# A change to a kernel

A Trainium2 kernel in raw Bass. Each change is traced through the code before it is run; then its result is given, and at the end why.

## The inputs

The reference program's inputs, by name, type and shape:

~~~text
x: float32 [32, 128, 128]
ctx_1024: float32 [32, 77, 128]
fside_Bx16xSxS2_0: float32 [32, 16, 128, 77]
mask_BxS2_bf1: bool [32, 77]
L0_attn_Wq: float32 [128, 128]
L0_attn_bq: float32 [128]
L0_attn_Wk: float32 [128, 128]
L0_attn_bk: float32 [128]
L0_attn_Wv: float32 [128, 128]
L0_attn_bv: float32 [128]
L0_xattn_Wq: float32 [128, 128]
L0_xattn_bq: float32 [128]
L0_xattn_Wkv: float32 [128, 256]
L0_xattn_bkv: float32 [256]
L0_xattn_Wp: float32 [128, 128]
L0_xattn_bp: float32 [128]
L0_ffn_gate_w: float32 [8, 128]
L0_ffn_wg: float32 [8, 64, 128]
L0_ffn_wu: float32 [8, 64, 128]
L0_ffn_wd: float32 [8, 128, 64]
L0_ffn_sg: float32 [64, 128]
L0_ffn_su: float32 [64, 128]
L0_ffn_sd: float32 [128, 64]
L1_attn_norm_w: float32 [128]
L1_attn_norm_b: float32 [128]
L1_attn_qkv_w: float32 [3072, 128]
L1_attn_out_w: float32 [128, 1024]
L1_xattn_ln_gamma: float32 [128]
L1_xattn_ln_beta: float32 [128]
L1_xattn_w_q: float32 [128, 1024]
L1_xattn_w_kv: float32 [128, 2048]
L1_xattn_w_out: float32 [1024, 128]
L1_xattn_b_out: float32 [128]
L1_xattn_gate: float32 [1]
L1_ffn_ln1_w: float32 [128]
L1_ffn_ln1_b: float32 [128]
L1_ffn_w1: float32 [512, 128]
L1_ffn_b1: float32 [512]
L1_ffn_ln2_w: float32 [512]
L1_ffn_ln2_b: float32 [512]
L1_ffn_w2: float32 [128, 512]
L1_ffn_b2: float32 [128]
L2_attn_Wq: float32 [128, 128]
L2_attn_bq: float32 [128]
L2_attn_Wk: float32 [128, 128]
L2_attn_bk: float32 [128]
L2_attn_Wv: float32 [128, 128]
L2_attn_bv: float32 [128]
L2_attn_Wo: float32 [128, 128]
L2_attn_bo: float32 [128]
L2_xattn_wq_w: float32 [128, 128]
L2_xattn_wk_w: float32 [128, 128]
L2_xattn_wv_w: float32 [128, 128]
L2_xattn_proj_w: float32 [128, 128]
L2_xattn_proj_b: float32 [128]
L2_ffn_w_router: float32 [128, 8]
L2_ffn_w1: float32 [8, 128, 512]
L2_ffn_w2: float32 [8, 256, 128]
L3_attn_Wq: float32 [128, 1024]
L3_attn_Wk: float32 [128, 1024]
L3_attn_Wv: float32 [128, 1024]
L3_attn_Wo: float32 [1024, 128]
L3_attn_bo: float32 [128]
L3_xattn_Wq1: float32 [8, 128, 16]
L3_xattn_Wk1: float32 [8, 128, 16]
L3_xattn_Wv1: float32 [8, 128, 16]
L3_xattn_Wo1: float32 [128, 128]
L3_xattn_Wq2: float32 [8, 128, 16]
L3_xattn_Wk2: float32 [8, 128, 16]
L3_xattn_Wv2: float32 [8, 128, 16]
L3_xattn_Wo2: float32 [128, 128]
L3_xattn_E1: float32 [64, 128]
L3_xattn_D1: float32 [128, 64]
L3_xattn_E2: float32 [64, 128]
L3_xattn_D2: float32 [128, 64]
L3_xattn_g1: float32 [128]
L3_xattn_b1: float32 [128]
L3_xattn_g2: float32 [128]
L3_xattn_b2: float32 [128]
L3_xattn_g3: float32 [128]
L3_xattn_b3: float32 [128]
L3_ffn_w_gate: float32 [512, 128]
L3_ffn_w_up: float32 [512, 128]
L3_ffn_w_down: float32 [128, 512]
~~~

## The kernel

This version passes the check below. Parts that the changes do not touch are left out, as marked.

~~~python
from contextlib import ExitStack, contextmanager
import concourse.bass as bass
from concourse import mybir
P = 128
D = 128
B = 32
T = 128
S2 = 77
G = 4
LANES = 2
LOOPS = B // (G * LANES)
EPS = 1e-5
# ... lines 13 to 33 left out
    def sb(self, name, shape, dt=F32):
        return self.ctx.enter_context(self.nc.sbuf_tensor(name, shape, dt))
# ... lines 36 to 42 left out
        self.core, self.nc, self.name = core, core.nc, name
# ... lines 44 to 46 left out
    def sb(self, name, shape, dt=F32):
        return self.ctx.enter_context(self.nc.sbuf_tensor(f"{self.name}_{name}", shape, dt))
    def ps(self, name, shape, dt=F32):
        return self.ctx.enter_context(self.nc.psum_tensor(f"{self.name}_{name}", shape, dt))
    def sem(self, name):
        self.sems.append(self.nc.alloc_semaphore(f"{self.name}_{name}"))
        return self.sems[-1]
# ... lines 54 to 60 left out
    def __init__(self, st, g=G, turned=True):
        self.st, self.nc, self.core, self.g = st, st.nc, st.core, g
        self.xg = st.sb("xg", [P, LANES, g, D])
        self.xT = st.sb("xT", [P, LANES, g * T]) if turned else None
# ... lines 65 to 72 left out
        self.xT_ready = st.sem("xT_ready")
# ... lines 74 to 82 left out
    def pe_turn(self, pe, p, n, ps):
        pe.wait_ge(self.x_copied, n)
        for b in range(self.g):
            last = pe.transpose(ps[:, b * T:(b + 1) * T], self.xg[:, p, b, :], self.core.ident[:, :])
        last.then_inc(self.x_turned, 1)
    def act_turned(self, act, p, n, ps):
        act.wait_ge(self.x_turned, n)
        act.activation(self.xT[:, p, :], ps[:, 0:self.g * T], ACT.Copy).then_inc(self.xT_ready, 1)
    def dve_credit(self, dve):
        dve.sem_inc(self.x_written, LANES)
    def dve_stats(self, dve, p, n, y, ready, count):
        dve.wait_ge(ready, count)
        dve.wait_ge(self.x_copied, n)
        dve.tensor_tensor(self.r[:, p], y, self.xg[:, p], ALU.add).then_inc(self.sum_ready, 1)
        self.dve_moments(dve, p, n)
# ... lines 98 to 107 left out
    def pool_rstd(self, pool, p, n):
        pool.wait_ge(self.var_ready, n)
        pool.tensor_tensor(self.ve[:, p, :], self.mv[:, p, :, 1], self.core.eps[:, 0:self.g], ALU.add).then_inc(self.eps_added, 1)
        pool.wait_ge(self.eps_added, n)
        pool.tensor_tensor(self.rstd[:, p, :], self.ve[:, p, :], self.core.mhalf[:, 0:self.g],
                           ALU.pow).then_inc(self.rstd_ready, 1)
    def dve_write(self, dve, i, p, n):
        dve.wait_ge(self.rstd_ready, n)
        at = i * (self.g * LANES) + p * self.g
        for b in range(self.g):
            out = self.core.x[:, bass.ds(at + b, 1), :]
            last = dve.tensor_scalar(out.rearrange("p a d -> p (a d)"), self.r[:, p, b, :], self.mv[:, p, b, 0:1],
                                     self.rstd[:, p, b:b + 1], ALU.subtract, ALU.mult)
        last.then_inc(self.x_written, 1)
def quantized_attention(core):
    nc = core.nc
    with Stage(core, "l0a") as st:
        res = Residual(st)
# ... lines 126 to 143 left out
        a_turned, aT_ready, y_done = st.sem("a_turned"), st.sem("aT_ready"), st.sem("y_done")
# ... lines 145 to 247 left out
HEADS = 16
# ... lines 249 to 263 left out
def small_head_attention(core, name, bq, bk, bv, bp, masked, biased):
# ... lines 265 to 267 left out
    with Stage(core, name) as st:
        wq, wk, wv, wp = (core.w[f"{name}_{k}"] for k in ("wq", "wk", "wv", "wp"))
        bank = [[st.ps(f"bank{p}{c}", [P, 512]) for c in range(4)] for p in range(LANES)]
        KB, TURN, Y, Q, PV, RT = 3, 3, 3, 2, 0, 1
        SCORE_BANK = [1, 2, 0]
        xg, xT, xb = st.sb("xg", [P, LANES, D]), st.sb("xT", [P, LANES, T]), st.sb("xb", [P, LANES, 1, D])
        cT = st.sb("cT", [P, LANES, S2])
# ... lines 275 to 284 left out
        x_copied, x_turned, xT_ready, xb_ready = st.sem("x_copied"), st.sem("x_turned"), st.sem("xT_ready"), st.sem("xb_ready")
        c_copied, k_done, kT_ready = st.sem("c_copied"), st.sem("k_done"), st.sem("kT_ready")
        spread, q_done, v_ready, q_ready = st.sem("spread"), st.sem("q_done"), st.sem("v_ready"), st.sem("q_ready")
        scores_done, top_ready, shifted, exped = st.sem("scores_done"), st.sem("top_ready"), st.sem("shifted"), st.sem("exped")
        e_turned, eT_ready, o_done, inverted = st.sem("e_turned"), st.sem("eT_ready"), st.sem("o_done"), st.sem("inverted")
        summed, summed_inv, oT_ready, y_done = st.sem("summed"), st.sem("summed_inv"), st.sem("oT_ready"), st.sem("y_done")
        r_turned, rT_ready = st.sem("r_turned"), st.sem("rT_ready")
        y_ready, sum_ready, x_written = st.sem("y_ready"), st.sem("sum_ready"), st.sem("x_written")
# ... lines 293 to 301 left out
        with nc.Block() as block:
# ... lines 303 to 364 left out
            def _(pe):
# ... lines 366 to 418 left out
                def output(u, p):
# ... lines 420 to 518 left out
                def add(u, p):
                    dve.wait_ge(xb_ready, count(u))
                    dve.wait_ge(y_ready, count(u))
                    dve.tensor_tensor(r[:, p], y[:, p], xb[:, p], ALU.add).then_inc(sum_ready, 1)
                    dve.wait_ge(sum_ready, count(u))
                    n2.dve_moments(dve, p, count(u), r[:, p])
# ... lines 525 to 544 left out
def mixture(core, name, router, chunks, outputs, over_all):
    nc = core.nc
    E, K = 8, 2
    NC, NY = len(chunks), len(outputs)
    with Stage(core, name) as st:
        res = Residual(st)
        pa = [st.ps(f"pa{p}", [P, 512]) for p in range(LANES)]
        py = [st.ps(f"py{p}", [P, 512]) for p in range(LANES)]
# ... lines 553 to 564 left out
        hidden_done, silu_ready, h_ready = [st.sem(f"hidden_done{p}") for p in range(LANES)], [st.sem(f"silu_ready{p}") for p in range(LANES)], [st.sem(f"h_ready{p}") for p in range(LANES)]
        y_done, added = [st.sem(f"y_done{p}") for p in range(LANES)], [st.sem(f"added{p}") for p in range(LANES)]
# ... lines 567 to 575 left out
        with nc.Block() as block:
            @block.gpsimd
            def _(pool):
# ... lines 579 to 581 left out
                def body(i, first, last):
                    if first:
                        copy(0, 0)
                        copy(0, 1)
                    for p in range(LANES):
                        if not first:
                            res.pool_rstd(pool, p, group(i - 1, p))
                    for p in range(LANES):
                        if not last:
                            pool.wait_ge(added[p], i * (NY - 1) + 1)
                            copy(i + 1, p)
                    for p in range(LANES):
                        if last:
                            res.pool_rstd(pool, p, group(i, p))
                iterations(pool, body)
            @block.tensor
            def _(pe):
# ... lines 599 to 634 left out
                def body(i, first, last):
# ... lines 636 to 655 left out
            def _(act):
# ... lines 657 to 660 left out
                def body(i, first, last):
                    if first:
                        head(0)
                    for c, (_, _, m) in enumerate(chunks):
                        for p in range(LANES):
                            act.wait_ge(hidden_done[p], i * NC + c + 1)
                            act.activation(sg[0:m, p, :], pg[p][0:m, :], ACT.Silu).then_inc(silu_ready[p], 1)
                        if c == 0:
                            for p in range(LANES):
                                act.wait_ge(lowered, group(i, p))
                                act.activation(ex[:, p], ex[:, p], ACT.Exp).then_inc(exped, 1)
                    if not last:
                        head(i + 1)
                iterations(act, body)
            @block.vector
            def _(dve):
# ... lines 677 to 731 left out
                def body(i, first, last):
# ... lines 733 to 766 left out
HD = 64
# ... lines 768 to 777 left out
def wide_head_attention(core, name, wq, wk, wv, wo, kind, norm, bias_row, gate):
# ... lines 779 to 782 left out
    st = core.stage
    bank = [[st.ps(f"bank{p}{c}", [P, 512]) for c in range(4)] for p in range(2)]
    TURN, Q, KB, V, Y, OT = 2, (3, 0), (1, 2), (3, 0), 1, (3, 0)
    xg, xT = st.sb("xg", [P, 2, D]), st.sb("xT", [P, 2, T])
# ... lines 787 to 790 left out
    if kind == "cross":
        cT = st.sb("cT", [P, 2, S2])
        c_copied = st.sem("c_copied")
    qk = [st.sb("qT", [P, 2, 8, T]), st.sb("kT", [P, 2, 8, 2, T if not soft else K])]
    whole, padded = qk
# ... lines 796 to 803 left out
    x_copied, x_turned, xT_ready = st.sem("x_copied"), st.sem("x_turned"), st.sem("xT_ready")
# ... lines 805 to 808 left out
    o_ready, o_turned, oT_ready, y_done = st.sem("o_ready"), st.sem("o_turned"), st.sem("oT_ready"), st.sem("y_done")
    y_ready, sum_ready, x_written = st.sem("y_ready"), st.sem("sum_ready"), st.sem("x_written")
# ... lines 811 to 813 left out
    with nc.Block() as block:
# ... lines 815 to 839 left out
        def _(pe):
# ... lines 841 to 897 left out
            def output(t, p):
# ... lines 899 to 928 left out
        def _(act):
# ... lines 930 to 966 left out
            def output(t, p):
# ... lines 968 to 989 left out
        def _(dve):
# ... lines 991 to 1038 left out
            def normalize(t, p):
                for c, (h0, h1) in enumerate(SUMMED):
                    heads = bank[p][c][:, 0:(h1 - h0) * (HD + 1)].rearrange("p (h d) -> p h d", d=HD + 1)
# ... lines 1042 to 1074 left out
def ternary_rows(core, st, w_qkv, w_out):
    nc = core.nc
    NB = 24
    part, mean, inv = st.sb("wpart", [P, NB + 1]), st.sb("wmean", [P, NB + 1]), st.sb("winv", [P, NB + 1])
# ... lines 1079 to 1125 left out
        core.stage = st
# ... lines 1127 to 1134 left out
        core.stage = st
# ... lines 1136 to 1146 left out
        core.stage = st
        w = core.w
        wide_head_attention(core, "l3a", w["l3a_wq"], w["l3a_wk"], w["l3a_wv"], w["l3a_wo"], "linear", None, "bo3", None)
class Norm:
    def __init__(self, st, name, g):
        self.core, self.g = st.core, g
# ... lines 1153 to 1168 left out
    def dve_stats(self, dve, p, src):
        for b in range(self.g):
            last = dve.bn_stats(self.bn[:, p, b, :], src[:, b, :])
        last.then_inc(self.bn_ready, 1)
# ... lines 1173 to 1182 left out
    def pool_rstd(self, pool, p, n):
        pool.wait_ge(self.var_ready, n)
        pool.tensor_tensor(self.ve[:, p, :], self.mv[:, p, :, 1], self.core.eps[:, 0:self.g], ALU.add
                           ).then_inc(self.eps_added, 1)
        pool.wait_ge(self.eps_added, n)
        pool.tensor_tensor(self.rstd[:, p, :], self.ve[:, p, :], self.core.mhalf[:, 0:self.g], ALU.pow
                           ).then_inc(self.rstd_ready, 1)
# ... lines 1190 to 1234 left out
def ternary_weights(core, st, group, pairs):
    nc = core.nc
    k = len(pairs)
    part, mean, inv = st.sb("wpart", [P, k]), st.sb("wmean", [P, k]), st.sb("winv", [P, k])
# ... lines 1239 to 1265 left out
def quantized_gelu_mlp(core):
    nc = core.nc
    g, H, C = 1, 512, 4
    with Stage(core, "l1f") as st:
# ... lines 1270 to 1273 left out
        wide = core.wide
# ... lines 1275 to 1279 left out
        py = [st.ps(f"py{p}", [P, 512]) for p in range(LANES)]
# ... lines 1281 to 1286 left out
        a_turned, aT_ready, h_done, h_biased = st.sem("a_turned"), st.sem("aT_ready"), st.sem("h_done"), st.sem("h_biased")
        gelu_ready = st.sem("gelu_ready")
        h_turned, hT_ready, y_done = st.sem("h_turned"), st.sem("hT_ready"), st.sem("y_done")
        sum_ready, x_written = st.sem("sum_ready"), st.sem("x_written")
        with nc.Block() as block:
# ... lines 1292 to 1331 left out
            def _(act):
                def slot(t, p, at, pair):
# ... lines 1334 to 1340 left out
                    if exists(at, 1):
                        act.wait_ge(a_turned, count(t + 1))
                        act.activation(aT[:, o, :], pa[o][:, 0:T], ACT.Copy).then_inc(aT_ready, 1)
                skewed_slots(act, slot, 2, 3)
            @block.vector
            def _(dve):
                core.wait_load(dve, "const")
                core.wait_load(dve, "wide")
                def slot(t, p, at, pair):
# ... lines 1350 to 1353 left out
                    if exists(at, 0):
                        dve.wait_ge(f1_ready, count(t))
                        dve.wait_ge(h_done, count(t))
# ... lines 1357 to 1374 left out
                    if exists(at, -2):
                        dve.wait_ge(f2_ready, count(t - 2))
                        dve.wait_ge(xb_ready, count(t - 2))
                        dve.wait_ge(y_done, count(t - 2))
# ... lines 1379 to 1414 left out
def kernelized_attention(core):
    nc = core.nc
    hd, HW = D // HEADS, D + HEADS
    with Stage(core, "l2a") as st:
        res = Residual(st)
# ... lines 1420 to 1427 left out
        den, y, yT = st.sb("den", [P, LANES, G * HEADS]), st.sb("y", [P, LANES, 512]), st.sb("yT", [P, LANES, 512])
# ... lines 1429 to 1431 left out
        den_ready, inverted, y_ready = st.sem("den_ready"), st.sem("inverted"), st.sem("y_ready")
        y_turned, yT_ready, y_done = st.sem("y_turned"), st.sem("yT_ready"), st.sem("y_done")
        with nc.Block() as block:
# ... lines 1435 to 1443 left out
            def _(pe):
                core.wait_load(pe, "const")
                core.wait_load(pe, "l2a")
                with pe.Fori(0, LOOPS) as i:
                    for p in range(LANES):
                        res.pe_turn(pe, p, i * LANES + p + 1, pa[p])
                    for p in range(LANES):
                        pe.wait_ge(res.xT_ready, i * LANES + p + 1)
# ... lines 1452 to 1477 left out
                    for p in range(LANES):
                        pe.wait_ge(y_ready, i * LANES + p + 1)
# ... lines 1480 to 1483 left out
                    for p in range(LANES):
                        pe.wait_ge(yT_ready, i * LANES + p + 1)
# ... lines 1486 to 1488 left out
                        core.add_bias(pe, pv[p][:, :], "bo2", G).then_inc(y_done, 1)
            @block.scalar
            def _(act):
                core.wait_load(act, "const")
                with act.Fori(0, LOOPS) as i:
                    for p in range(LANES):
                        res.act_turned(act, p, i * LANES + p + 1, pa[p])
                    for p in range(LANES):
                        act.wait_ge(proj_done, (i * LANES + p) * 3 + 3)
                        act.activation(v[:, p, :], pv[p][:, :], ACT.Copy).then_inc(v_ready, 1)
# ... lines 1499 to 1502 left out
                    for p in range(LANES):
                        act.wait_ge(q_turned, i * LANES + p + 1)
                        act.activation(eqT[:, p, :], pa[p][:, :], ACT.Copy).then_inc(qT_ready, 1)
                    for p in range(LANES):
                        act.wait_ge(y_turned, i * LANES + p + 1)
                        act.activation(yT[:, p, :], pk[p][:, :], ACT.Copy).then_inc(yT_ready, 1)
            @block.vector
            def _(dve):
# ... lines 1511 to 1514 left out
                with dve.Fori(0, LOOPS) as i:
                    for p in range(LANES):
# ... lines 1517 to 1519 left out
                        for k, (e, ps) in enumerate(((eq, pq), (ek, pk))):
                            dve.wait_ge(top_ready, (i * LANES + p) * 2 + k + 1)
                            dve.tensor_tensor(by_head(e[:, p, :]), by_head(ps[p][:, :]),
                                              top[:, p, k, :].unsqueeze(2).to_broadcast([P, G * HEADS, hd]), ALU.subtract
                                              ).then_inc(shifted, 1)
                    for p in range(LANES):
                        dve.wait_ge(kv_done, (i * LANES + p) * 4 + 4)
                        dve.tensor_tensor(kv[:, p, :, 0:D], pk[p][:, :].rearrange("p (g d) -> p g d", g=G),
                                          core.mask_blk8.unsqueeze(1).to_broadcast([P, G, D]), ALU.mult)
                        dve.tensor_tensor(kv[:, p, :, D:HW], pv[p][:, 0:G].unsqueeze(2).to_broadcast([P, G, HEADS]),
                                          core.mask_h8.unsqueeze(1).to_broadcast([P, G, HEADS]), ALU.mult).then_inc(kv_ready, 1)
                    for p in range(LANES):
# ... lines 1532 to 1537 left out
                        dve.tensor_tensor(by_head(y[:, p, :]), by_head(pq[p][:, :]),
                                          den[:, p, :].unsqueeze(2).to_broadcast([P, G * HEADS, hd]), ALU.mult).then_inc(y_ready, 1)
                    for p in range(LANES):
                        res.dve_stats(dve, p, i * LANES + p + 1, pv[p][:, :].rearrange("p (g d) -> p g d", g=G),
                                      y_done, i * LANES + p + 1)
                    for p in range(LANES):
                        res.dve_write(dve, i, p, i * LANES + p + 1)
class FactorHeads:
    H, E, R = 8, 16, 8
    def __init__(self, core, st, name, bank, wq, wk, wv, wo, masked, keys):
        self.core, self.bank, self.masked, self.K = core, bank, masked, keys
# ... lines 1549 to 1564 left out
        self.v_ready = st.sem(f"{name}_v_ready")
        self.a_done = st.sem(f"{name}_a_done")
        self.a_ready = st.sem(f"{name}_a_ready")
        self.q_turned = st.sem(f"{name}_q_turned")
# ... lines 1569 to 1576 stand in the diff
    def pe_project(self, pe, p, n, xT, src):
        core, K = self.core, self.K
        for out, w, x, rows in ((1, self.wq, xT, T), (2, self.wk, src, K), (3, self.wv, src, K)):
            for b in range(G):
                last = pe.matmul(self.bank[p][out][0:rows, b * D:(b + 1) * D], x[:, p, b * rows:(b + 1) * rows], w[:, :],
                                 start=(b == 0), stop=True, skip_group_check=True)
        last.then_inc(self.proj_done, 1)
    def pe_factor(self, pe, p, n):
        pe.wait_ge(self.k_ready, n)
        pe.wait_ge(self.v_ready, n)
        for b in range(G):
            at = slice(b * D, (b + 1) * D)
            last = pe.matmul(self.bank[p][2][:, at], self.k[0:self.K, p, at], self.v[0:self.K, p, at], start=True, stop=True)
        last.then_inc(self.a_done, 1)
        pe.wait_ge(self.q_ready, n)
        for b in range(G):
            at = slice(b * D, (b + 1) * D)
            last = pe.transpose(self.bank[p][1][:, at], self.q[:, p, at], self.core.ident)
        last.then_inc(self.q_turned, 1)
    def pe_heads(self, pe, p, n):
        pe.wait_ge(self.a_ready, n)
        pe.wait_ge(self.qT_ready, n)
        for b in range(G):
            at = slice(b * D, (b + 1) * D)
# ... lines 1601 to 1611 stand in the diff
    def act_exp(self, act, p, n):
        act.wait_ge(self.q_low, n)
        act.activation(self.q[:, p, :], self.q[:, p, :], ACT.Exp, scale=0.5).then_inc(self.q_exp, 1)
        act.wait_ge(self.k_low, n)
        act.activation(self.k[0:self.K, p, :], self.k[0:self.K, p, :], ACT.Exp, scale=0.5).then_inc(self.k_exp, 1)
    def act_turned(self, act, p, n):
        act.wait_ge(self.q_turned, n)
        act.activation(self.qT[:, p, :], self.bank[p][1][:, :], ACT.Copy).then_inc(self.qT_ready, 1)
    def act_heads(self, act, p, n):
        act.wait_ge(self.b_done, n)
        act.activation(self.bT[:, p, :], self.bank[p][3][:, :], ACT.Copy).then_inc(self.bT_ready, 1)
    def by_head(self, ap):
        return ap.rearrange("p (h e) -> p h e", e=self.E)
    def dve_low(self, dve, p, n):
        GH = G * self.H
        dve.wait_ge(self.proj_done, n)
        q_src = self.bank[p][1][:, :]
        if self.masked:
            dve.tensor_tensor(self.by_head(self.q[:, p, :]), self.by_head(q_src),
                              self.core.diag_mask.unsqueeze(1).to_broadcast([P, GH, self.E]), ALU.add).then_inc(self.q_masked, 1)
            dve.wait_ge(self.q_masked, n)
            q_src = self.q[:, p, :]
        K = self.K
        dve.tensor_reduce(self.top[:, p, 0, :], self.by_head(q_src), AX.X, ALU.max).then_inc(self.q_top, 1)
        dve.tensor_reduce(self.top[0:K, p, 1, :], self.by_head(self.bank[p][2][0:K, :]), AX.X, ALU.max).then_inc(self.k_top, 1)
        dve.wait_ge(self.q_top, n)
        dve.tensor_tensor(self.by_head(self.q[:, p, :]), self.by_head(q_src),
                          self.top[:, p, 0, :].unsqueeze(2).to_broadcast([P, GH, self.E]), ALU.subtract).then_inc(self.q_low, 1)
        dve.wait_ge(self.k_top, n)
        dve.tensor_tensor(self.by_head(self.k[0:K, p, :]), self.by_head(self.bank[p][2][0:K, :]),
                          self.top[0:K, p, 1, :].unsqueeze(2).to_broadcast([K, GH, self.E]), ALU.subtract).then_inc(self.k_low, 1)
    def dve_normalize(self, dve, p, n):
        GH = G * self.H
        for j, (t, rows, exped, summed, inverted, ready) in enumerate((
                (self.k, self.K, self.k_exp, self.k_sum, self.k_inv, self.k_ready),
                (self.q, P, self.q_exp, self.q_sum, self.q_inv, self.q_ready))):
            tot = self.tot[0:rows, p, j, :]
            dve.wait_ge(exped, n)
            dve.tensor_reduce(tot, self.by_head(t[0:rows, p, :]), AX.X, ALU.add).then_inc(summed, 1)
            dve.wait_ge(summed, n)
            dve.reciprocal(tot, tot).then_inc(inverted, 1)
            dve.wait_ge(inverted, n)
            dve.tensor_tensor(self.by_head(t[0:rows, p, :]), self.by_head(t[0:rows, p, :]),
                              tot.unsqueeze(2).to_broadcast([rows, GH, self.E]), ALU.mult).then_inc(ready, 1)
    def dve_factor(self, dve, p, n):
        dve.wait_ge(self.a_done, n)
        dve.tensor_tensor(self.am[:, p, :].rearrange("p (g d) -> p g d", g=G), self.bank[p][2][:, :].rearrange("p (g d) -> p g d", g=G),
                          self.core.mask_blk16.unsqueeze(1).to_broadcast([P, G, D]), ALU.mult).then_inc(self.a_ready, 1)
# ... lines 1660 to 1671 stand in the diff
    with Stage(core, "l3x") as st:
        res = Residual(st)
        w = core.w
        bank = [[st.ps(f"bank{p}{c}", [P, 512]) for c in range(4)] for p in range(LANES)]
        def flat(name):
            return st.sb(name, [P, LANES, 512])
        m1 = FactorHeads(core, st, "m1", bank, w["l3x_wq1"], w["l3x_wk1"], w["l3x_wv1"], w["l3x_wo1"], True, T)
        m2 = FactorHeads(core, st, "m2", bank, w["l3x_wq2"], w["l3x_wk2"], w["l3x_wv2"], w["l3x_wo2"], False, S2)
        bufs = (flat("q"), flat("k"), flat("v"), st.sb("top", [P, LANES, 2, 32]), st.sb("tot", [P, LANES, 2, 32]),
                flat("am"), flat("qT"), flat("bT"), st.sb("lt", [P, LANES, 2, 1024]))
        m1.buffers(*bufs)
# ... lines 1683 to 1693 stand in the diff
            return (i * of + k) * LANES + p + 1
        def pe_turn_y(pe, i, p, k):
            pe.wait_ge(y_ready, part(i, k, p, 3))
            for b in range(G):
                last = pe.transpose(bank[p][0][:, b * T:(b + 1) * T], y[:, p, b, :], core.ident)
            last.then_inc(turned, 1)
        def act_turned_y(act, i, p, k):
            act.wait_ge(turned, part(i, k, p, 2))
            act.activation(yT[:, p, :], bank[p][0][:, :], ACT.Copy).then_inc(yT_ready, 1)
        def dve_sum(dve, i, p, k, before, ready, count):
            dve.wait_ge(ready, count)
            dve.tensor_tensor(s[:, p], bank[p][0][:, :].rearrange("p (g d) -> p g d", g=G), before[:, p], ALU.add
                              ).then_inc(y_summed, 1)
            dve.wait_ge(y_summed, part(i, k, p, 3))
# ... lines 1708 to 1836 stand in the diff
    with Stage(core, "l3f") as st:
        wg, wu, wd = st.sb("wg", [P, H], BF16), st.sb("wu", [P, H], BF16), st.sb("wd", [P, C, D], BF16)
        mean = ternary_weights(core, st, "l3f", [(core.w["l3f_wg"][:, :], wg[:, :]), (core.w["l3f_wu"][:, :], wu[:, :]),
                                                 (core.w["l3f_wd"][:, :, :].rearrange("p c d -> p (c d)"),
                                                  wd[:, :, :].rearrange("p c d -> p (c d)"))])
        n2 = Norm(st, "n2", g)
        q1, q2 = TokenQuant(st, "q1", g, D), TokenQuant(st, "q2", g, H)
        pt = [st.ps(f"pt{p}", [P, 2 * 512], BF16) for p in range(LANES)]
        pg, pu = [st.ps(f"pg{p}", [P, H]) for p in range(LANES)], [st.ps(f"pu{p}", [P, H]) for p in range(LANES)]
        py = [st.ps(f"py{p}", [P, 512]) for p in range(LANES)]
        aT, hT = st.sb("aT", [P, LANES, T], BF16), st.sb("hT", [P, LANES, C * T], BF16)
        f = st.sb("f", [P, LANES, 3])
        sg, h, r = st.sb("sg", [P, LANES, H]), st.sb("h", [P, LANES, g, H]), st.sb("r", [P, LANES, g, D])
        f_ready, a_turned, aT_ready, hidden_done = st.sem("f_ready"), st.sem("a_turned"), st.sem("aT_ready"), st.sem("hidden_done")
        silu_ready, h_ready, f2_ready = st.sem("silu_ready"), st.sem("h_ready"), st.sem("f2_ready")
        h_turned, hT_ready, y_done = st.sem("h_turned"), st.sem("hT_ready"), st.sem("y_done")
        sum_ready, x_written = st.sem("sum_ready"), st.sem("x_written")
        with nc.Block() as block:
            @block.gpsimd
            def _(pool):
                core.wait_load(pool, "const")
                def slot(t, p, at, pair):
                    if exists(at, -1):
                        n2.pool_rstd(pool, 1 - p, count(t - 1))
                skewed_slots(pool, slot, 1, 2)
            @block.tensor
            def _(pe):
                def slot(t, p, at, pair):
                    o = 1 - p
                    if exists(at, -1):
# ... lines 1867 to 1875 left out
                        last.then_inc(y_done, 1)
# ... lines 1877 to 1884 left out
            def _(act):
                def slot(t, p, at, pair):
                    o = 1 - p
                    if exists(at, 0):
                        act.wait_ge(f_ready, count(t))
                        act.wait_ge(hidden_done, count(t))
                        act.activation(sg[:, p, :], pg[p][:, :], ACT.Silu, scale=f[:, p, 0:1]).then_inc(silu_ready, 1)
                    if exists(at, -1):
                        act.wait_ge(h_turned, count(t - 1))
                        act.activation(hT[:, o, :], pt[o][:, 0:C * T], ACT.Copy).then_inc(hT_ready, 1)
                    if exists(at, 1):
                        act.wait_ge(a_turned, count(t + 1))
                        act.activation(aT[:, o, :], pg[o].ap().bitcast(BF16)[:, 0:T], ACT.Copy).then_inc(aT_ready, 1)
                skewed_slots(act, slot, 1, 2)
            @block.vector
            def _(dve):
                core.wait_load(dve, "const")
                def slot(t, p, at, pair):
# ... lines 1903 to 1907 left out
                    if now:
                        dve.wait_ge(silu_ready, count(t))
                        dve.scalar_tensor_tensor(h[:, p, 0, :], pu[p][:, :], f[:, p, 1:2], sg[:, p, :], ALU.mult, ALU.mult
                                                 ).then_inc(h_ready, 1)
                    if nxt:
                        q1.guard(dve, o, count(t + 1))
                    if now:
                        dve.wait_ge(h_ready, count(t))
# ... lines 1916 to 1933 left out
                    if before:
                        dve.wait_ge(f2_ready, count(t - 1))
                        dve.wait_ge(y_done, count(t - 1))
# ... lines 1937 to 1947 left out
def set_up(core, d, first):
    nc = core.nc
    core.x = core.load("x", d["x"], [P, B, D])
    nident = 128
    const = core.load("const", d["const"], [P, d["const"].shape[1]], group="const")
    core.ident = const[:, 0:128]
    core.mask_h8 = const[:, 128:144]
    core.mask_blk8 = const[:, 144:272]
    core.band = const[:, 272:400]
    core.tril = const[:, 400:528]
    core.mask_h16 = const[:, 528:536]
    core.mask_blk16 = const[:, 536:664]
    core.diag_mask = const[:, 664:680]
    core.pieces = const[:, 680:682]
    core.mhalf = const[:, 682:698]
    core.iota8 = const[:, 698:706]
    core.sel = const[:, 706:706 + 1024 + 512]
    core.eps = const[:, 2242:2258]
    cols = core.load("cols", d["cols"], [P, len(COLS)], group="const")
    core.col = lambda name: cols[:, COLS.index(name):COLS.index(name) + 1]
# ... lines 1968 to 1973 left out
    core.add_bias = add_bias
    core.ones_sq = core.sb("ones_sq", [P, P])
    core.ident16 = core.sb("ident16", [P, P], FP16)
    core.identb = core.sb("identb", [P, P], BF16)
    core.bandb = core.sb("bandb", [P, P], BF16)
    place_weights(core, d)
    core.fside = d["fside"]
# ... lines 1981 to 1983 left out
    core.wide_at = at
    core.wide1 = lambda name: core.w["wide"][:, at[name][0]:at[name][0] + at[name][1]]
    core.wide = lambda name, width, g: core.wide1(name).unsqueeze(1).to_broadcast([P, g, width])
    core.groups = {}
    core.gsem = {}
    for _, _, g in core.loads + [load for loads in core.later for load in loads]:
        core.groups[g] = core.groups.get(g, 0) + 16
    for g in core.groups:
        core.gsem[g] = nc.alloc_semaphore(f"loaded_{g}")
    def wait_load(eng, g):
        if g in core.groups:
            eng.wait_ge(core.gsem[g], core.groups[g])
    core.wait_load = wait_load
# ... lines 1997 to 2025 left out
def place_weights(core, d):
    core.later = [[] for _ in STAGE_GROUPS]
# ... lines 2028 to 2033 left out
    for name, group, shape in d["weights"]:
# ... lines 2035 to 2039 left out
        flat = region[k % 2][0:shape[0], used[k]:used[k] + n]
        used[k] += n
        tile = flat if len(shape) == 2 else flat.rearrange("p (a b) -> p a b", b=shape[2])
        core.w[name] = tile
        core.later[k].append((tile, d[name], group))
    core.cT = core.w["cT"]
# ... lines 2046 to 2079 left out
    return np.concatenate([np.asarray(a, np.float64) for a in parts], 1).astype(np.float32)
def lay_out(inputs):
# ... lines 2082 to 2084 left out
    wide = lambda v, n: ct(np.broadcast_to(v[None, :], (128, n)))
# ... lines 2086 to 2097 left out
    def add(name, group, arr, shape=None):
        d[name] = ct(arr)
        W.append((name, group, list(arr.shape)))
    for k in "qkv":
        add(f"l0_w{k}", "l0a", a[f"L0_attn_W{k}"].T)
    add("cT", "ctx", a["ctx_1024"].transpose(2, 0, 1))
    add("mask", "mask", np.broadcast_to(a["mask_BxS2_bf1"].view(np.uint8)[None], (3, B, S2)))
# ... lines 2105 to 2112 left out
    wd = np.zeros((2, 64, 8, 128), np.float32)
# ... lines 2114 to 2116 left out
    add("l0f_sd", "l0f", np.concatenate([a["L0_ffn_sd"].T, np.zeros((64, 128), np.float32)]))
# ... lines 2118 to 2127 left out
    add("wide", "wide", np.broadcast_to(np.concatenate([wide_rows[k] for k, _ in WIDE])[None], (128, sum(n for _, n in WIDE))))
# ... lines 2129 to 2139 left out
        add(f"l3a_w{k}", "l3a", a[f"L3_attn_W{k}"])
    add("l3a_wo", "l3a", a["L3_attn_Wo"].reshape(8, 128, 128).transpose(1, 0, 2))
    for k in "12":
        for t in "qkv":
            add(f"l3x_w{t}{k}", "l3x", a[f"L3_xattn_W{t}{k}"].transpose(1, 0, 2).reshape(128, 128))
# ... lines 2145 to 2151 stand in the diff
    return d, W, a, add
def build(nc, d, out, only=None):
    with ExitStack() as ctx:
        core = Core(nc, ctx)
        set_up(core, d, True)
# ... lines 2157 to 2161 left out
        write_out(core, out, [g for _, _, g in core.loads] + [g for k in run if k + 1 < 12 for _, _, g in core.later[k + 1]])
def prepare(inputs):
    d, W, a, add = lay_out(inputs)
    d["weights"] = W
    return d
STAGE_GROUPS = [("l0a",), ("l0x",), ("l0f",), ("l1a",), ("l1x",), ("l1f",), ("l2a",), ("l2x",), ("l2f",), ("l3a",), ("l3x",), ("l3f",)]
STAGES_ = [quantized_attention, masked_cross_attention, shared_and_routed_experts, windowed_attention, gated_cross_attention, quantized_gelu_mlp, kernelized_attention, biased_cross_attention, routed_experts, linear_attention, factor_transformer, quantized_gated_mlp]
def kernel(**inputs):
    import numpy as np
# ... lines 2171 to 2183 left out
    return np.ascontiguousarray(np.asarray(result.results[0]["out_0"]).transpose(1, 0, 2))
~~~

## The check

Each version is built for the chip and then run in the instruction-level simulator with its race detector on. The run must end, and the outputs must be finite and agree with the reference within bounds. A version can fail by a data race, a semaphore race, a deadlock, NaN or inf, wrong values, a read of memory that it has not written, or a refusal by the build. The simulator fills memory that was never written with NaN and refuses most reads of bytes that still belong to an earlier tile.

## Change 1, to the kernel above

~~~diff
--- before.py
+++ after.py
@@ -1569,8 +1569,8 @@
         self.qT_ready = st.sem(f"{name}_qT_ready")
         self.b_done = st.sem(f"{name}_b_done")
         self.bT_ready = st.sem(f"{name}_bT_ready")
-        self.spread = st.sem(f"{name}_spread")
-        self.y_done = st.sem(f"{name}_y_done")
+        self.spread = [[st.sem(f"{name}_spread{p}{k}") for k in range(2)] for p in range(LANES)]
+        self.y_done = [st.sem(f"{name}_y_done{p}") for p in range(LANES)]
     def buffers(self, q, k, v, top, tot, am, qT, bT, lt):
         self.q, self.k, self.v, self.top, self.tot, self.am, self.qT, self.bT, self.lt = q, k, v, top, tot, am, qT, bT, lt
         return self
@@ -1601,11 +1601,11 @@
             last = pe.matmul(self.bank[p][3][:, at], self.am[:, p, at], self.qT[:, p, at], start=True, stop=True)
         last.then_inc(self.b_done, 1)
     def pe_output(self, pe, i, p, b):
-        pe.wait_ge(self.spread, (i * G + b) * LANES + p + 1)
+        pe.wait_ge(self.spread[p][b % 2], i * (G // 2) + b // 2 + 1)
         for r in range(self.R):
             last = pe.matmul(self.bank[p][0][:, b * D:(b + 1) * D], self.lt[:, p, b % 2, r * T:(r + 1) * T], self.wo[:, r, :],
                              start=(r == 0), stop=(r == self.R - 1))
-        last.then_inc(self.y_done, 1)
+        last.then_inc(self.y_done[p], 1)
     def act_value(self, act, p, n):
         act.wait_ge(self.proj_done, n)
         act.activation(self.v[0:self.K, p, :], self.bank[p][3][0:self.K, :], ACT.Copy).then_inc(self.v_ready, 1)
@@ -1660,12 +1660,13 @@
     def spread_heads(self, eng, i, p, b):
         eng.wait_ge(self.bT_ready, i * LANES + p + 1)
         if b >= 2:
-            eng.wait_ge(self.y_done, (i * G + b - 2) * LANES + p + 1)
-        return eng.tensor_tensor(
+            eng.wait_ge(self.y_done[p], i * G + b - 1)
+        eng.tensor_tensor(
             self.lt[:, p, b % 2, :].rearrange("p (r h a) -> p r h a", r=self.R, h=self.H),
             self.bT[:, p, b * T:(b + 1) * T].rearrange("p (a r) -> p r a", r=self.R).unsqueeze(2).to_broadcast(
                 [P, self.R, self.H, T // self.R]),
-            self.core.mask_h16.unsqueeze(1).unsqueeze(3).to_broadcast([P, self.R, self.H, T // self.R]), ALU.mult)
+            self.core.mask_h16.unsqueeze(1).unsqueeze(3).to_broadcast([P, self.R, self.H, T // self.R]), ALU.mult
+        ).then_inc(self.spread[p][b % 2], 1)
 def factor_transformer(core):
     nc = core.nc
     BN = 64
@@ -1683,11 +1684,12 @@
         m2.buffers(*bufs)
         cT = st.sb("cT", [P, LANES, G * S2])
         y, s = st.sb("y", [P, LANES, G, D]), st.sb("s", [P, LANES, G, D])
-        yT, zT = flat("yT"), st.sb("zT", [BN, LANES, 512])
+        yT, zT = flat("yT"), st.sb("zT", [96, LANES, 512])
         h = flat("h")
         norms = [Norm(st, f"n{k}", G) for k in range(3)]
         c_copied, turned, yT_ready = st.sem("c_copied"), st.sem("turned"), st.sem("yT_ready")
         y_summed, y_normed, y_weighted, y_ready = st.sem("y_summed"), st.sem("y_normed"), st.sem("y_weighted"), st.sem("y_ready")
+        padded = st.sem("padded")
         z1_done, z1_ready, h_done, h_ready = st.sem("z1_done"), st.sem("z1_ready"), st.sem("h_done"), st.sem("h_ready")
         z2_done, z2_ready, f_done = st.sem("z2_done"), st.sem("z2_ready"), st.sem("f_done")
         def part(i, k, p, of):
@@ -1708,129 +1710,162 @@
             norms[k].dve_moments(dve, p, i * LANES + p + 1, s[:, p])
         def dve_norm(dve, i, p, k):
             norms[k].dve_apply(dve, p, i * LANES + p + 1, s[:, p], s[:, p]).then_inc(y_normed, 1)
-            dve.wait_ge(y_normed, part(i, k, p, 3))
-            dve.tensor_tensor(s[:, p], s[:, p], core.wide(f"g{k + 1}", D, G), ALU.mult).then_inc(y_weighted, 1)
-            dve.wait_ge(y_weighted, part(i, k, p, 3))
-            dve.tensor_tensor(y[:, p], s[:, p], core.wide(f"b{k + 1}x", D, G), ALU.add).then_inc(y_ready, 1)
+        def pool_norm(pool, i, p, k):
+            norms[k].pool_rstd(pool, p, i * LANES + p + 1)
+            pool.wait_ge(y_normed, part(i, k, p, 3))
+            pool.tensor_tensor(s[:, p], s[:, p], core.wide(f"g{k + 1}", D, G), ALU.mult).then_inc(y_weighted, 1)
+            pool.wait_ge(y_weighted, part(i, k, p, 3))
+            pool.tensor_tensor(y[:, p], s[:, p], core.wide(f"b{k + 1}x", D, G), ALU.add).then_inc(y_ready, 1)
+        def steps(eng, work):
+            def body(i, first):
+                work((0, i, 0), None, None if first else (2, i - 1, 1))
+                work((0, i, 1), (0, i, 0), None)
+                work((1, i, 0), (0, i, 1), None)
+                work((1, i, 1), (1, i, 0), None)
+                work(None, (1, i, 1), (2, i, 0))
+            body(0, True)
+            with eng.Fori(1, LOOPS) as i:
+                body(i, False)
+            work(None, None, (2, LOOPS - 1, 1))
+        attention = (m1, m2)
         with nc.Block() as block:
             @block.gpsimd
             def _(pool):
                 core.wait_load(pool, "const")
                 core.wait_load(pool, "ctx")
-                with pool.Fori(0, LOOPS) as i:
-                    for p in range(LANES):
+                core.wait_load(pool, "wide")
+                def work(heads, output, mlp):
+                    if heads and heads[0] == 0:
+                        _, i, p = heads
                         res.pool_copy(pool, i, p, i * LANES + p + 1)
                         pool.tensor_copy(cT[:, p, :].rearrange("p (g s) -> p g s", g=G),
                                          core.cT[:, bass.ds((i * LANES + p) * G, G), :]).then_inc(c_copied, 1)
-                    for k in range(3):
-                        for p in range(LANES):
-                            norms[k].pool_rstd(pool, p, i * LANES + p + 1)
-                    for p in range(LANES):
+                    if output:
+                        k, i, p = output
+                        attention[k].spread_heads(pool, i, p, 1)
+                        attention[k].spread_heads(pool, i, p, 3)
+                    if mlp:
+                        _, i, p = mlp
+                        pool_norm(pool, i, p, 2)
                         res.pool_rstd(pool, p, i * LANES + p + 1)
+                    if output:
+                        pool_norm(pool, i=output[1], p=output[2], k=output[0])
+                steps(pool, work)
             @block.tensor
             def _(pe):
                 core.wait_load(pe, "const")
                 core.wait_load(pe, "l3x")
-                with pe.Fori(0, LOOPS) as i:
-                    lanes = [(p, i * LANES + p + 1) for p in range(LANES)]
-                    for p, n in lanes:
-                        res.pe_turn(pe, p, n, bank[p][0])
-                    for p, n in lanes:
-                        pe.wait_ge(res.xT_ready, n)
-                        m1.pe_project(pe, p, n, res.xT, res.xT)
-                    for p, n in lanes:
-                        m1.pe_factor(pe, p, n)
-                    for p, n in lanes:
-                        m1.pe_heads(pe, p, n)
-                    for b in range(G):
-                        for p, n in lanes:
-                            m1.pe_output(pe, i, p, b)
-                    for p, n in lanes:
-                        pe_turn_y(pe, i, p, 0)
-                    for p, n in lanes:
-                        pe.wait_ge(yT_ready, part(i, 0, p, 2))
-                        pe.wait_ge(c_copied, n)
-                        m2.pe_project(pe, p, n, yT, cT)
-                    for p, n in lanes:
-                        m2.pe_factor(pe, p, n)
-                    for p, n in lanes:
-                        m2.pe_heads(pe, p, n)
-                    for b in range(G):
-                        for p, n in lanes:
-                            m2.pe_output(pe, i, p, b)
-                    for p, n in lanes:
-                        pe_turn_y(pe, i, p, 1)
-                    for p, n in lanes:
-                        pe.wait_ge(yT_ready, part(i, 1, p, 2))
-                        pe.matmul(bank[p][1][0:BN, :], w["l3x_e1"][:, :], yT[:, p, :], start=True, stop=True).then_inc(z1_done, 1)
-                    for p, n in lanes:
-                        pe.wait_ge(z1_ready, n)
-                        pe.matmul(bank[p][2][:, :], w["l3x_d1"][:, :], zT[:, p, :], start=True, stop=True).then_inc(h_done, 1)
-                    for p, n in lanes:
-                        pe.wait_ge(h_ready, n)
-                        pe.matmul(bank[p][3][0:BN, :], w["l3x_e2"][:, :], h[:, p, :], start=True, stop=True).then_inc(z2_done, 1)
-                    for p, n in lanes:
-                        pe.wait_ge(z2_ready, n)
+                def work(heads, output, mlp):
+                    if heads:
+                        k, i, p = heads
+                        n = i * LANES + p + 1
+                        if k == 0:
+                            res.pe_turn(pe, p, n, bank[p][0])
+                        else:
+                            pe_turn_y(pe, i, p, 0)
+                    if mlp:
+                        pe_turn_y(pe, mlp[1], mlp[2], 1)
+                    if heads:
+                        if k == 0:
+                            pe.wait_ge(res.xT_ready, n)
+                            m1.pe_project(pe, p, n, res.xT, res.xT)
+                        else:
+                            pe.wait_ge(yT_ready, part(i, 0, p, 2))
+                            pe.wait_ge(c_copied, n)
+                            m2.pe_project(pe, p, n, yT, cT)
+                    if mlp:
+                        _, j, l = mlp
+                        m = j * LANES + l + 1
+                        pe.wait_ge(yT_ready, part(j, 1, l, 2))
+                        pe.matmul(bank[l][1][0:BN, :], w["l3x_e1"][:, :], yT[:, l, :], start=True, stop=True).then_inc(z1_done, 1)
+                    if output:
+                        attention[output[0]].pe_output(pe, output[1], output[2], 0)
+                    if mlp:
+                        pe.wait_ge(z1_ready, m)
+                        pe.matmul(bank[l][2][:, :], w["l3x_d1"][:, :], zT[:, l, :], start=True, stop=True).then_inc(h_done, 1)
+                    if output:
+                        attention[output[0]].pe_output(pe, output[1], output[2], 1)
+                    if mlp:
+                        pe.wait_ge(h_ready, m)
+                        pe.matmul(bank[l][3][0:BN, :], w["l3x_e2"][:, :], h[:, l, :], start=True, stop=True).then_inc(z2_done, 1)
+                    if heads:
+                        attention[k].pe_factor(pe, p, n)
+                    if output:
+                        attention[output[0]].pe_output(pe, output[1], output[2], 2)
+                    if mlp:
+                        pe.wait_ge(z2_ready, m)
                         for b in range(G):
-                            last = pe.matmul(bank[p][0][:, b * D:(b + 1) * D], zT[:, p, b * T:(b + 1) * T], w["l3x_d2"][:, :],
+                            last = pe.matmul(bank[l][0][:, b * D:(b + 1) * D], zT[:, l, b * T:(b + 1) * T], w["l3x_d2"][:, :],
                                              start=True, stop=True)
                         last.then_inc(f_done, 1)
+                    if heads:
+                        attention[k].pe_heads(pe, p, n)
+                    if output:
+                        attention[output[0]].pe_output(pe, output[1], output[2], 3)
+                steps(pe, work)
             @block.scalar
             def _(act):
                 core.wait_load(act, "const")
-                with act.Fori(0, LOOPS) as i:
-                    lanes = [(p, i * LANES + p + 1) for p in range(LANES)]
-                    for p, n in lanes:
-                        res.act_turned(act, p, n, bank[p][0])
-                    for m, k in ((m1, 0), (m2, 1)):
-                        for p, n in lanes:
-                            m.act_value(act, p, n)
-                        for p, n in lanes:
-                            m.act_exp(act, p, n)
-                        for p, n in lanes:
-                            m.act_turned(act, p, n)
-                        for p, n in lanes:
-                            m.act_heads(act, p, n)
-                        for p, n in lanes:
-                            act_turned_y(act, i, p, k)
-                    for p, n in lanes:
-                        act.wait_ge(z1_done, n)
-                        act.activation(zT[:, p, :], bank[p][1][0:BN, :], ACT.Copy).then_inc(z1_ready, 1)
-                    for p, n in lanes:
-                        act.wait_ge(h_done, n)
-                        act.activation(h[:, p, :], bank[p][2][:, :], ACT.Silu).then_inc(h_ready, 1)
-                    for p, n in lanes:
-                        act.wait_ge(z2_done, n)
-                        act.activation(zT[:, p, :], bank[p][3][0:BN, :], ACT.Copy).then_inc(z2_ready, 1)
+                act.wait_ge(padded, 1)
+                def work(heads, output, mlp):
+                    if heads:
+                        k, i, p = heads
+                        n = i * LANES + p + 1
+                        if k == 0:
+                            res.act_turned(act, p, n, bank[p][0])
+                        else:
+                            act_turned_y(act, i, p, 0)
+                    if mlp:
+                        _, j, l = mlp
+                        m = j * LANES + l + 1
+                        act_turned_y(act, j, l, 1)
+                    if heads:
+                        attention[k].act_value(act, p, n)
+                    if mlp:
+                        act.wait_ge(z1_done, m)
+                        act.activation(zT[0:BN, l, :], bank[l][1][0:BN, :], ACT.Copy).then_inc(z1_ready, 1)
+                        act.wait_ge(h_done, m)
+                        act.activation(h[:, l, :], bank[l][2][:, :], ACT.Silu).then_inc(h_ready, 1)
+                        act.wait_ge(z2_done, m)
+                        act.activation(zT[0:BN, l, :], bank[l][3][0:BN, :], ACT.Copy).then_inc(z2_ready, 1)
+                    if heads:
+                        attention[k].act_exp(act, p, n)
+                        attention[k].act_turned(act, p, n)
+                        attention[k].act_heads(act, p, n)
+                steps(act, work)
             @block.vector
             def _(dve):
                 core.wait_load(dve, "const")
-                core.wait_load(dve, "wide")
+                dve.memset(zT[64:96, :, :], 0.0).then_inc(padded, 1)
+                dve.wait_ge(padded, 1)
                 res.dve_credit(dve)
-                with dve.Fori(0, LOOPS) as i:
-                    lanes = [(p, i * LANES + p + 1) for p in range(LANES)]
-                    for m, k in ((m1, 0), (m2, 1)):
-                        for p, n in lanes:
-                            m.dve_low(dve, p, n)
-                        for p, n in lanes:
-                            m.dve_normalize(dve, p, n)
-                        for p, n in lanes:
-                            m.dve_factor(dve, p, n)
-                        for b in range(G):
-                            for p, n in lanes:
-                                m.spread_heads(dve, i, p, b).then_inc(m.spread, 1)
-                        for p, n in lanes:
-                            dve_sum(dve, i, p, k, res.xg if k == 0 else y, m.y_done, part(i, G - 1, p, G))
-                        for p, n in lanes:
-                            dve_norm(dve, i, p, k)
-                    for p, n in lanes:
-                        dve_sum(dve, i, p, 2, y, f_done, n)
-                    for p, n in lanes:
-                        dve_norm(dve, i, p, 2)
-                    for p, n in lanes:
-                        res.dve_stats(dve, p, n, y[:, p], y_ready, part(i, 2, p, 3))
-                    for p, n in lanes:
-                        res.dve_write(dve, i, p, n)
+                def work(heads, output, mlp):
+                    if output:
+                        q, j, l = output
+                        attention[q].spread_heads(dve, j, l, 0)
+                    if heads:
+                        k, i, p = heads
+                        n = i * LANES + p + 1
+                        attention[k].dve_low(dve, p, n)
+                    if output:
+                        attention[q].spread_heads(dve, j, l, 2)
+                    if mlp:
+                        _, f, o = mlp
+                        dve_sum(dve, f, o, 2, y, f_done, f * LANES + o + 1)
+                    if heads:
+                        attention[k].dve_normalize(dve, p, n)
+                        attention[k].dve_factor(dve, p, n)
+                    if mlp:
+                        dve_norm(dve, f, o, 2)
+                    if output:
+                        dve_sum(dve, j, l, q, res.xg if q == 0 else y, attention[q].y_done[l], (j + 1) * G)
+                    if mlp:
+                        res.dve_stats(dve, o, f * LANES + o + 1, y[:, o], y_ready, part(f, 2, o, 3))
+                    if output:
+                        dve_norm(dve, j, l, q)
+                    if mlp:
+                        res.dve_write(dve, f, o, f * LANES + o + 1)
+                steps(dve, work)
 def quantized_gated_mlp(core):
     nc = core.nc
     g, H, C = 1, 512, 4
@@ -2145,7 +2180,7 @@
         wo = a[f"L3_xattn_Wo{k}"].reshape(128, 8, 16).transpose(2, 1, 0)
         add(f"l3x_wo{k}", "l3x", np.broadcast_to(wo[None], (8, 16, 8, 128)).reshape(128, 8, 128))
         add(f"l3x_e{k}", "l3x", a[f"L3_xattn_E{k}"].T)
-        add(f"l3x_d{k}", "l3x", a[f"L3_xattn_D{k}"].T)
+        add(f"l3x_d{k}", "l3x", np.concatenate([a[f"L3_xattn_D{k}"].T, np.zeros((32, 128), np.float32)]))
     add("l3f_wg", "l3f", a["L3_ffn_w_gate"].T)
     add("l3f_wu", "l3f", a["L3_ffn_w_up"].T)
     add("l3f_wd", "l3f", a["L3_ffn_w_down"].T.reshape(4, 128, 128).transpose(1, 0, 2))
~~~

### Trace

1. The diff, in order.
 - `FactorHeads.__init__`: `spread` becomes four semaphores (lane by parity of `b`), and `y_done` becomes one per lane.
 - `pe_output`: its wait and increment use the new semaphores.
 - `spread_heads`: the y_done wait is per lane, and the increment moves inside.
 - `zT` grows from 64 to 96 partitions. `padded` is new. `l3x_d1`/`l3x_d2` gain 32 zero rows.
 - The gains, biases and rstd of the norms move to Pool in `pool_norm`, using `y_normed`, `y_weighted`, `y_ready`.
 - `steps` replaces the lane loops by five slots per iteration. Iteration 0 is peeled and a tail slot is added.
 - The Pool, PE, Activation and DVE bodies are rewritten around `work(heads, output, mlp)`. DVE drops its wait for "wide", and Pool gains it.

2. Slots for i = 0, from `body(0, True)`:
 - A: heads (0,0,0).
 - B: heads (0,0,1), output (0,0,0).
 - C: heads (1,0,0), output (0,0,1).
 - D: heads (1,0,1), output (1,0,0).
 - E: output (1,0,1), mlp (2,0,0).
 - The next A has heads (0,1,0) and mlp (2,0,1).

3. New spread counts. `pe_output` waits `self.spread[p][b % 2]` for `i * (G // 2) + b // 2 + 1`: at i = 0, b = 0 and 1 wait for 1 and b = 2 and 3 wait for 2. At i = 3 they wait for 7 and 8. Parity 0 is incremented only by DVE (b = 0, 2), parity 1 only by Pool (b = 1, 3). Before b = 2, `y_done[p]` must reach `i * G + b - 1` = 1, which is matmul group b = 0 done. Before b = 3 it must reach 2. Each value is met by one increment only, and the half of `lt` being overwritten has been read. This closes.

4. Does slot B cycle? PE issues turn and project for lane 1, output 0, output 1, factor, output 2, heads, output 3. DVE issues spread 0, `dve_low`, spread 2 (waits y_done[0] >= 1, given by output 0, which sits before factor), normalize, factor, then the sum waiting for `(j + 1) * G` = 4. Pool's spreads 1 and 3 need y_done[0] at most 2. `pe_factor` needs `k_ready` and `q_ready`, both after spread 2 on DVE, and nothing there needs PE output 2. No cycle here.

5. Lane buffers in slots B to D. `lt` is shared by m1 and m2. In D, m2's first spread for lane 0 has no y_done wait because b < 2. It waits m2's `bT_ready`, which follows m2's `b_done` on PE in slot C, after m1's output 3 of slot B. The Trainium skill (TensorE: Matmul & The Clock Gate) states that matmuls start and complete in program order, so the reads of `lt` are over. `bank[p][0]` is retaken by `pe_turn_y` after `y_ready`, which follows DVE's sum through `y_normed`. Both close.

6. Padding. `dve.memset(zT[64:96, :, :], 0.0)` raises `padded`. Activation waits for it before any slot, and PE reads all 96 rows only after `z1_ready`, which Activation raises. Activation writes rows 0 to 63. `l3x_d1` and `l3x_d2` become 96 rows, matching `zT`. The later copies never touch rows 64 to 95, so zeros stay.

7. "wide" on DVE: `core.wide(f"g{k + 1}", ...)` and the bias now appear only in `pool_norm`, and Pool waits "wide". The removed wait has no remaining user in the printed DVE body. Pool's new operands (`bT`, `lt`, `s`, `y`, the "wide" gains and biases, `mask_h16`) are all SBUF, which Pool may access.

8. The order of `turned`: the PE sequence is (k0,p0) in C, (k0,p1) in D, (k1,p0) in E, (k1,p1) in the next A. `part(i, k, p, 2)` gives 1, 2, 3, 4 for i = 0, and 5 for the next iteration's C. It agrees with program order.

9. The order of `y_summed`. `dve_sum` raises it by 1 and then does `dve.wait_ge(y_summed, part(i, k, p, 3))`, with `part` = `(i * of + k) * LANES + p + 1`. On DVE:
 - B: (k0,p0): count 1, wait 1.
 - C: (k0,p1): count 2, wait 2.
 - D: (k1,p0): count 3, wait 3.
 - E: both an output (1,0,1) and an mlp (2,0,0). Which comes first?

 The DVE body reads `if mlp: ... dve_sum(dve, f, o, 2, y, f_done, f * LANES + o + 1)`, and only later `if output: dve_sum(dve, j, l, q, ...)`. So (k2,p0) comes first: count 4, wait `(0 * 3 + 2) * 2 + 0 + 1` = 5.

10. Could anything else bring `y_summed` to 5? Its only printed increment is in `dve_sum`, called only on DVE. The fifth would be the output's sum for (k1,p1), later in the same DVE stream and behind the blocked wait. The diff leaves `part` and `dve_sum` as they were. DVE therefore never passes this wait.

11. Does DVE reach that point? It first needs `f_done` >= 1. In E, PE does the lane 0 turn on `y_ready` >= 3 (raised in D), then E1, output 0 (spread by DVE at slot start), D1, output 1 (Pool spread, issued before its norm), E2, output 2 (DVE spread 2, issued before the sum), then D2 and `f_done`. Activation serves z1, h and z2 with no DVE dependency. So f_done arrives, the sum runs, and the wait for 5 sees 4.

12. The same swap exists on Pool: in E, `pool_norm(pool, i, p, 2)` waits `y_normed` >= `part(0,2,0,3)` = 5 ahead of the output's `pool_norm` for (k1,p1). DVE also runs `dve_norm` for mlp first, giving 4. The same mismatch sits in a second semaphore, though DVE is stuck before it. Pool first stops at `var_ready` of norm 2, whose moments come after the blocked DVE wait.

13. Races ahead of that point: xg is written once per lane before the stall, `s` of lane 0 is rewritten in D only after Pool's reads of B (through `y_ready`, PE turn, `yT_ready` and m2's chain), and `q`, `k`, `v` are overwritten after m2's `proj_done`, which PE reaches after m1's matmuls. None is open in the printed lines.

14. Weighing: the block in E of iteration 0 is certain on every schedule, because one engine waits for an increment behind its own wait. The Pool-side mismatch comes later and adds nothing. The forecast is that the run stops with DVE waiting on `y_summed` >= 5 at 4, and PE, Activation and Pool then stall behind it.

Verdict before the run: it deadlocks (chance of passing: 2 in 100).

### Result

The version deadlocked.

~~~text
DeadlockException: Deadlock detected!
simulate(): machine quiescent with 28 timeline(s) still parked — deadlock:
  core 0 I-12614: parked on SemWait { wait: SyncWait { sync_type: semaphore, id: 190, ant_name: Some("l3x_n2_var_ready"), wait_mode: sem_ge_imm, wait_value: Some(1), wait_reg: None }, receive_overhead_ns: 35 }
  core 0 I-13128: parked on SemWait { wait: SyncWait { sync_type: semaphore, id: 119, ant_name: Some("l3x_x_copied"), wait_mode: sem_ge_reg, wait_value: None, wait_reg: Some("PE_tmp_13125") }, receive_overhead_ns: 29 }
[cut]
~~~

## Trying a fix

Steps 9 to 12 hold: Pool's wait on `l3x_n2_var_ready` for 1 and PE's on `l3x_x_copied` follow; the cut hides DVE's. `part` must rank lane 0's MLP fourth, lane 1's second attention fifth. Slot A also cycles: `pe_factor` needs `dve_normalize`, behind the `f_done` wait; the sum moves.

~~~diff
--- before.py
+++ after.py
@@ -1694,5 +1694,8 @@
         z2_done, z2_ready, f_done = st.sem("z2_done"), st.sem("z2_ready"), st.sem("f_done")
         def part(i, k, p, of):
-            return (i * of + k) * LANES + p + 1
+            rank = k * LANES + p + 1
+            if of == 3:
+                rank = ((1, 2), (3, 5), (4, 6))[k][p]
+            return i * (of * LANES) + rank
         def pe_turn_y(pe, i, p, k):
             pe.wait_ge(y_ready, part(i, k, p, 3))
@@ -1850,11 +1853,10 @@
                     if output:
                         attention[q].spread_heads(dve, j, l, 2)
-                    if mlp:
-                        _, f, o = mlp
-                        dve_sum(dve, f, o, 2, y, f_done, f * LANES + o + 1)
                     if heads:
                         attention[k].dve_normalize(dve, p, n)
                         attention[k].dve_factor(dve, p, n)
                     if mlp:
+                        _, f, o = mlp
+                        dve_sum(dve, f, o, 2, y, f_done, f * LANES + o + 1)
                         dve_norm(dve, f, o, 2)
                     if output:
~~~

The four counts read through `part(..., 3)` now follow DVE and Pool order, so `y_summed` waits for 4 and then 5 in slot E. In slot A of later iterations DVE normalizes and factors first, so PE passes `pe_factor` and reaches `f_done`. `turned` and `yT_ready` keep their counts. The shared buffers close through `y_ready` and `x_written`. Left-out lines of `Norm` and `pool_copy`, and a race that the stall hid, remain the risk. Chance of passing: 85 in 100.

The patched version passed the check.

The pass confirms that the two edits together suffice; the patched version was not run on a chip. They cure the faults, but the moved sum was not tested alone, so the cycle that it removes is read from the code. "`part` must rank" is too strong: in slot E, DVE and Pool could instead take the output before the MLP. "Slot A also cycles" holds from iteration 1. The MLP's sum no longer precedes `dve_normalize`; D2 before `pe_factor` on PE would also mend that.

## Why change 1 failed

The rule is in the code: `y_summed` is one shared counter, and `dve_sum` adds 1 and then waits for a value computed from (k, p), so `part` and the order of the sums have to agree. Before the change, the loops over `LANES` inside each phase ran the sums in (k, p) order.

A second rule is one of stream order between two engines. From iteration 1, slot A has heads and an mlp but no output. PE issues `pe_factor` ahead of the matmuls that raise `f_done`, while DVE takes the mlp's sum ahead of `dve_normalize`. Each engine then waits for an increment behind the other's wait. The old bodies finished both attentions before the mlp, which kept these waits apart. The first stall hid this one.

A chip would hang too: the wait is unsatisfiable, which the Trainium skill (Debugging Trainium Hangs) lists among the causes of hangs.

The trace in hindsight. The forecast was right. Step 9 decided it: count 4 against a wait of 5 recounts correctly, and step 10 closes off other increments. Step 12 predicted the stop printed for Pool. One clause of step 1 is false: the rstd of the norms did not move to Pool, since the old Pool body already called `norms[k].pool_rstd`; the gains and biases moved. Nothing in the forecast rests on it.

The second mismatch of step 12, `y_normed` >= 5 on Pool ahead of the output's norm, is real but was never reached. The patched version lacks it, since the new ranks in `part` give 4 to the mlp and 5 to the output, in the order in which DVE and Pool issue them. The PE wait on `x_copied` supports step 11: PE had finished the slot, so `f_done` arrived.

The trace checked slot B for a cycle in step 4 and slot E in step 11, but not the slot A that carries heads and an mlp. That is where the second fault lay.

The first result settles nothing about races beyond the stall. The patched version's pass found none there in the simulator. Step 7 covers only the printed DVE lines; the helper bodies `dve_moments` and `dve_apply` are left out.

To carry over. When a change merges phases into skewed slots while several phases still share one counting semaphore, list the increments of each slot in program order, above all in a slot where two roles raise the same counter, and compare them with every wait value computed from (i, k, p). Then check each combination of roles for a cycle between engines, the first steady iteration included.
